# A change to a kernel

A Trainium2 kernel in Tile for eight cores. Each change is traced through the code before it is run; then its result is given, and at the end why.

## The inputs

From the reference program:

~~~python
kernel_name = 'mk_seq_preln_d1_jaxref_r4_f11473'
~~~

The reference program's inputs, by name, type and shape, before any split over the cores:

~~~text
L0_attn_x: bfloat16 [4, 1024, 256]
L0_attn_Wq: bfloat16 [256, 256]
L0_attn_bq: bfloat16 [256]
L0_attn_Wk: bfloat16 [256, 64]
L0_attn_bk: bfloat16 [64]
L0_attn_Wv: bfloat16 [256, 64]
L0_attn_bv: bfloat16 [64]
L0_attn_Wc: bfloat16 [64, 64]
L0_attn_We: bfloat16 [64, 64]
L0_attn_Wo: bfloat16 [256, 256]
L0_attn_bo: bfloat16 [256]
L0_attn_gamma: bfloat16 [256]
L0_attn_beta: bfloat16 [256]
L0_ffn_W_r: bfloat16 [256, 256]
L0_ffn_W_k: bfloat16 [256, 256]
L0_ffn_W_v: bfloat16 [256, 256]
L0_ffn_mu_r: bfloat16 [256]
L0_ffn_mu_k: bfloat16 [256]
~~~

## The kernel

This version passes the check below. Parts that the changes do not touch are left out, as marked.

~~~python
import numpy as np
import ml_dtypes
from concourse import mybir
import concourse.bass as bass
from concourse.replica_groups import get_cc_xor_peer_info
BF = mybir.dt.bfloat16
F32 = mybir.dt.float32
ACT = mybir.ActivationFunctionType
ALU = mybir.AluOpType
def input_shard_spec():
    return {"L0_attn_x": (("core_a", "core_b"), "hbm", None)}
def _consts():
    p = np.arange(128)
    cols = []
# ... lines 15 to 30 stand in the diff
    def __init__(self, banks, free):
        self.ops, self.banks, self.free = {}, banks, free
    def op(self, name, eng, dur, deps, fn=None, alloc=None, reads=(), prio=0.0):
        assert name not in self.ops, name
        self.ops[name] = dict(
            name=name, eng=eng, dur=dur, deps=list(deps), fn=fn, alloc=alloc, reads=list(reads), prio=prio
        )
    def order(self):
        ops, lat = self.ops, self.LAT
# ... lines 40 to 52 left out
        fin, free, todo = {}, dict(self.free), dict.fromkeys(ops)
# ... lines 54 to 82 left out
    def emit(self, fill):
        busy = self.free["PE"]
        for t, _, n in self.order():
            o = self.ops[n]
            if o["eng"] == "PE":
                fill(int(max(0.0, t - busy - 0.1) * self.FILL / 0.056))
                busy = t + o["dur"]
            if o["fn"] is not None:
                o["fn"]()
def kernel(tc, ins, outs):
    nc = tc.nc
    out = outs[0]
# ... lines 95 to 107 stand in the diff
    A = lambda n: 0.05 + n / 1200
    M = lambda *ns: sum(max(0.03, 0.003 + n * 0.00045) for n in ns)
    with contextlib.ExitStack() as st:
        pool = st.enter_context(tc.sbuf_pool(name="sb", bufs=1))
        psp = st.enter_context(tc.psum_pool(name="ps", bufs=7))
        psw = st.enter_context(tc.psum_pool(name="psw", bufs=1))
        def sb(shape, name, dt=BF):
            return pool.tile(shape, dt, name=name)
# ... lines 116 to 123 stand in the diff
        wkv = sb([128, 2, 128], "wkv")
        wc = sb([64, 64], "wc")
        we = sb([64, 64], "we")
        wq = sb([128, 2, 256], "wq")
        wo6 = sb([128, 3, 2, 256], "wo6")
        wo = sb([128, 3, 256], "wo")
# ... lines 130 to 136 stand in the diff
        ones = sb([128, 256], "ones")
        qbd = sb([128, 16, 2, 2, 32], "qbd")
        vbd = sb([128, 16, 4, 17], "vbd")
        mbd = sb([128, 128], "mbd")
# ... lines 141 to 147 stand in the diff
        def C(name):
            a, b = coff[name]
            return cst[:, a:b]
        eng = mybir.EngineType
        st.enter_context(tc.manual_schedule(engines={eng.PE, eng.Activation, eng.DVE, eng.Pool, eng.SP}))
        ld, la = nc.sync.dma_start, S.dma_start
        ld(out=xt[:, 2:4, :], in_=xv[:, 2:4, :])
        la(out=xt[:, 0:2, :], in_=xv[:, 0:2, :])
        ld(out=cst[:], in_=cdram[:, :])
        G.dma_start(out=wc[:], in_=I["attn_Wc"][:, :])
# ... lines 158 to 185 stand in the diff
                    out=wo[jj * 64 : jj * 64 + 64, jh, :],
# ... lines 187 to 216 stand in the diff
            )
        def rstd(rs, var):
            G.tensor_scalar_add(rs[:], var, 1e-5)
            G.tensor_tensor(out=rs[:], in0=rs[:], in1=mhalf[:, 0 : rs.shape[1]], op=ALU.pow)
        xn = sb([128, 4, 256], "xn")
        xnT = sb([128, 2, 512], "xnT")
        pstiles = {}
        def ln1(pr):
            stt, mv, rs = ln_tiles(2, f"a{pr}")
            def stats():
                for i in range(2):
                    V.bn_stats(out=stt[:, i, :], in_=xt[:, 2 * pr + i, :])
                for i in range(2):
                    V.bn_aggr(out=mv[:, i, :], in_=stt[:, i, :])
            op(f"st{pr}", "DVE", 0.9, [f"x{pr}"], stats)
            op(f"rs{pr}", "Pool", 0.94, [f"st{pr}"], lambda: rstd(rs, mv[:, :, 1]))
            for i in range(2):
                def norm(i=i, T=2 * pr + i):
                    V.tensor_scalar(
                        out=xn[:, T, :], in0=xt[:, T, :], scalar1=mv[:, i, 0:1], scalar2=rs[:, i : i + 1],
                        op0=ALU.subtract, op1=ALU.mult,
                    )
                op(f"xn{2*pr+i}", "DVE", 0.256, [f"rs{pr}"], norm)
            def tr():
                pt = pstiles["pt", pr] = ps("pt", (128, 2, 256), BF)
                for i in range(2):
# ... lines 243 to 249 stand in the diff
            )
        for pr in (1, 0):
# ... lines 252 to 259 stand in the diff
            pw = pstiles["pw"] = ps("pw", (128, 1024), BF)
# ... lines 261 to 279 stand in the diff
        op("pm", "PE", 0.08, ["wcT", "wc"], f, alloc="pm")
        op("mbd0", "ACT", 0.104, ["pm"], lambda: S.copy(out=mbd[0:64, 0:64], in_=pstiles["pm"][0:64, 0:64]), reads=["pm"])
        op("mbd1", "DVE", 0.135, ["pm"], lambda: V.tensor_copy(
            mbd[64:128, 64:128], pstiles["pm"][64:128, 0:64]), reads=["pm"])
        def f():
            pk = pstiles["pk"] = ps("pk")
            for k in range(2):
                P.matmul(pk[:, k * 128 : k * 128 + 128], lhsT=wkvT[:, k, :], rhs=mbd[:], start=True, stop=True)
        op("pk", "PE", M(128, 128), ["mbd0", "mbd1", "wkvT"], f, alloc="pk")
# ... lines 289 to 295 stand in the diff
            wk2[:], pstiles["pk"][:, 0:256].rearrange("p (k n) -> p k n", k=2)[:, :, 0:64].unsqueeze(2).to_broadcast([128, 2, 2, 64])),
            reads=["pk"])
        op("rbv", "ACT", 0.11, ["pkb"], lambda: S.copy(
            out=rowz[0:1, 320:384], in_=pstiles["pkb"][0:1, 64:128]), reads=["pkb"])
        op("rbk", "DVE", 0.135, ["pkb"], lambda: V.tensor_scalar_add(
            rowz[0:1, 256:320], pstiles["pkb"][0:1, 0:64], 1.0), reads=["pkb"])
        op("bk2", "DVE", 0.2, ["pkb"], lambda: V.tensor_scalar_add(
            bk2[0:1, :, :], pstiles["pkb"][0:1, 0:64].unsqueeze(1).to_broadcast([1, 2, 64]), 1.0), reads=["pkb"])
        repm = sb([128, 4, 4, 32], "repm")
        op("repm", "Pool", 0.55, ["cst"], lambda: G.tensor_copy(
            repm[:], ident.rearrange("p (m s) -> p m s", m=4).unsqueeze(2).to_broadcast([128, 4, 4, 32])))
        wq_v = wq[:].rearrange("p k (g jh jj f) -> p k jh jj g f", g=4, jh=2, jj=2)
# ... lines 308 to 310 left out
                op(f"wqp{k}{jh}", "Pool", 0.23, ["wq"], lambda k=k, jh=jh: G.tensor_copy(wqp[:, k, jh], wq_v[:, k, jh]))
        def f():
            for jh in range(2):
                G.tensor_copy(
                    rowz[0:1, jh * 128 : jh * 128 + 128].rearrange("p (jj g f) -> p jj g f", jj=2, g=4),
                    bqr[:].rearrange("p (g jh jj f) -> p jh jj g f", g=4, jh=2, jj=2)[:, jh],
                )
# ... lines 318 to 320 left out
        def kv(pr):
            e = sb([128, 2, 64], f"ke{pr}")
            def f():
                pkv = pstiles["pkv", pr] = ps("pkv", (128, 2, 128))
                for i in range(2):
                    T = 2 * pr + i
                    for k in range(2):
                        P.matmul(
                            pkv[:, i, :], lhsT=xnT[:, k, T * 128 : T * 128 + 128], rhs=wkvp[:, k, :], start=k == 0, stop=False
                        )
                    P.matmul(pkv[:, i, :], lhsT=ones[:, 0:128], rhs=rowz[:, 256:384], start=False, stop=True)
            op(f"kv{pr}", "PE", M(*[128] * 6), [f"xnT{pr}", "wkvp", "rbv", "rbk"], f, alloc=f"pkv{pr}")
            t2 = slice(2 * pr, 2 * pr + 2)
            op(f"kve{pr}", "ACT", 0.25, [f"kv{pr}"], lambda: S.activation(
                out=e[:], in_=pstiles["pkv", pr][:, :, 0:64], func=ACT.Exp, bias=mone[:]), reads=[f"pkv{pr}"], prio=3)
            op(f"kvv{pr}", "ACT", 0.158, [f"kv{pr}"], lambda: S.copy(
                out=vfull[:, t2, :, 0:16], in_=pstiles["pkv", pr][:, :, 64:128].rearrange("p t (g d) -> p t g d", g=4)),
                reads=[f"pkv{pr}"], prio=3)
            op(f"kvm{pr}", "DVE", 0.1, [f"kve{pr}"], lambda: V.tensor_scalar_min(e[:], e[:], 1.0), prio=3)
            def f():
                for i in range(2):
                    V.tensor_tensor(
                        out=kfm[:, 2 * pr + i].rearrange("p (g x) -> p g x", x=144)[:, :, 0:128].rearrange(
                            "p g (j y) -> p g j y", y=64)[:, :, :, 0:16],
                        in0=e[:, i].rearrange("p (g f) -> p g f", g=4).unsqueeze(2).to_broadcast([128, 4, 2, 16]),
                        in1=pstiles["pkv", pr][:, i, 0:64].rearrange("p (g f) -> p g f", g=4).unsqueeze(2).to_broadcast(
# ... lines 347 to 357 stand in the diff
                for g in range(4):
                    P.matmul(
# ... lines 360 to 389 stand in the diff
            e = sb([128, 256], f"kte{pr}")
            def f():
                pkT = pstiles["pkT", pr] = ps("pkT")
                for k in range(2):
                    P.matmul(
                        pkT[:, 0:256], lhsT=wk2[:, k].rearrange("p a b -> p (a b)"), rhs=xnT[:, k, cs], start=k == 0, stop=False
                    )
                P.matmul(pkT[:, 0:256], lhsT=bk2[:].rearrange("p a b -> p (a b)"), rhs=ones[:], start=False, stop=True)
            op(f"kT{pr}", "PE", M(*[256] * 3), [f"xnT{pr}", "wk2", "bk2"], f, alloc=f"pkT{pr}")
            op(f"kTe{pr}", "ACT", 0.35, [f"kT{pr}"], lambda: S.activation(
                out=e[:], in_=pstiles["pkT", pr][:, 0:256], func=ACT.Exp, bias=mone[:]), reads=[f"pkT{pr}"])
            op(f"kd{pr}", "DVE", D(256), [f"kTe{pr}"], lambda: V.scalar_tensor_tensor(
                out=kd[:, c8, :].rearrange("p a b -> p (a b)"), in0=e[:], scalar=1.0, in1=pstiles["pkT", pr][:, 0:256],
                op0=ALU.min, op1=ALU.max), reads=[f"pkT{pr}"])
            op(f"kbd{pr}", "DVE", D2(1024), [f"kd{pr}"], lambda: V.tensor_tensor(
                out=kbd[:, c8], in0=kd[:, c8].unsqueeze(2).to_broadcast([128, 8, 4, 32]),
                in1=C("kmask").rearrange("p (g s) -> p g s", g=4).unsqueeze(1).to_broadcast([128, 8, 4, 32]), op=ALU.mult))
            qe = sb([128, 2, 256], f"qe{pr}")
            qr = sb([128, 2, 256], f"qr{pr}")
            def f():
                pq = pstiles["pq", pr] = ps("pq", (128, 2, 256))
                for jh in range(2):
                    for k in range(2):
                        P.matmul(
                            pq[:, jh, :], lhsT=wqp[:, k, jh].rearrange("p a b c -> p (a b c)"), rhs=xnT[:, k, cs],
                            start=k == 0, stop=False,
                        )
                    P.matmul(
                        pq[:, jh, :], lhsT=rowz[:, jh * 128 : jh * 128 + 128], rhs=ones[:], start=False, stop=True
                    )
            op(f"q{pr}", "PE", M(*[256] * 6), [f"xnT{pr}", "rbq"] + [f"wqp{k}{j}" for k in range(2) for j in range(2)], f,
               alloc=f"pq{pr}")
# ... lines 422 to 425 left out
            op(f"qm{pr}", "DVE", 0.2, [f"qe{pr}"], lambda: V.tensor_scalar_min(qe[:], qe[:], 1.0))
            for jj in range(2):
                def f(jj=jj):
                    h = slice(jj * 64, jj * 64 + 64)
                    V.tensor_tensor(
                        out=qbd[h, c8, jj], in0=qe[h].rearrange("p j (c t) -> p c j t", c=8),
                        in1=qr[h].rearrange("p j (c t) -> p c j t", c=8), op=ALU.add,
                    )
                op(f"qb{pr}{jj}", "DVE", 0.335, [f"qm{pr}", f"qr{pr}"], f)
            def f():
                pv = pstiles["pv", pr] = ps("pv", (128, 2, 4, 64))
                for m in range(4):
                    P.matmul(
                        pv[:, :, m, :], lhsT=repm[:, m].rearrange("p a b -> p (a b)"),
                        rhs=vfull[:, 2 * pr : 2 * pr + 2, :, 0:16], start=True, stop=True,
                    )
            op(f"pv{pr}", "PE", M(*[128] * 4), [f"kvv{pr}", "repm"], f, alloc=f"pv{pr}")
            for gg in range(4):
                def f(gg=gg):
                    h = slice(32 * gg, 32 * gg + 32)
                    S.copy(
# ... lines 447 to 453 stand in the diff
            return qbd[:, c].rearrange("p a b c -> p (a b c)")
        xb = sb([128, 4, 256], "xb")
        for T in range(4):
            op(f"xb{T}", "Pool", 0.62, ["bet", f"x{T//2}"], lambda T=T: G.tensor_tensor(
                out=xb[:, T, :], in0=xt[:, T, :], in1=bet[:], op=ALU.add), prio=-4)
            op(f"onz{T}", "Pool", 0.17, [], lambda T=T: (G.memset(ons[T][:, 0:1, :], 0.0), G.memset(ons[T][:, 5:6, :], 0.0)))
        wsum = sb([128, 3], "wsum", F32)
# ... lines 461 to 478 stand in the diff
            wT[n] = sb([128, 2, 256], f"wT_{n}")
            def f(n=n):
                pwf = pstiles["pwf", n] = ps("pwf", (128, 2, 2, 128), BF)
# ... lines 482 to 488 stand in the diff
                    S.mul(out=wT[n][:], in_=src, mul=0.5)
# ... lines 490 to 503 stand in the diff
        wdeps = {n: [f"w{d}{n}{kc}" for d in ("cols", "omc") for kc in range(2)] for n in ("r", "k")}
        ssb = sb([128, 4, 4, 68], "ssb")
        oT = sb([128, 2, 512], "oT")
        a_sb = sb([128, 16, 128], "a_sb")
        x2 = sb([128, 4, 256], "x2")
        x2T = sb([128, 2, 513], "x2T")
        hal = sb([128, 2], "hal")
        of = out[:, :, :].rearrange("b s d -> (b s) d").rearrange("(r t p) d -> p t r d", r=8, t=4)
        def attn(T, pri):
            pr = T // 2
            def f():
                sc = pstiles["sc", T] = ps("sc", (128, 4, 128))
                P.matmul(
                    sc[:], lhsT=ident, rhs=C("causal").unsqueeze(1).to_broadcast([128, 4, 128]), start=True, stop=False
                )
                for i in range(4):
                    c = 4 * T + i
                    P.matmul(
                        sc[:, i, :], lhsT=kbd[:, c].rearrange("p a b -> p (a b)"), rhs=qchunk(c), start=False, stop=i == 3
                    )
# ... lines 524 to 550 stand in the diff
            op(f"om{T}", "DVE", 0.335, [f"rc{T}", f"onz{T}"], lambda: V.tensor_tensor(
                out=on[:, 1:5, :].rearrange("p c (g d) -> p c g d", g=4),
                in0=pstiles["po", T][:, :, :, 0:16],
                in1=rc[:].unsqueeze(3).to_broadcast([128, 4, 4, 16]), op=ALU.mult), reads=[f"po{T}"], prio=pri)
            def f():
                pt = pstiles["pto", T] = ps("pto", (128, 5, 128), BF)
                for i in range(5):
                    P.transpose(pt[:, i, :], on[:, i : i + 2, :].rearrange("p w d -> p (w d)"), ident)
            op(f"tro{T}", "PE", M(*[128] * 5), [f"om{T}"], f, alloc=f"pto{T}", prio=pri)
            for jj in range(2):
                def f(jj=jj):
                    h = slice(jj * 64, jj * 64 + 64)
                    S.copy(
                        out=oT[h, :, T * 128 : T * 128 + 128].rearrange("p j (c t) -> p c j t", c=4),
                        in_=pstiles["pto", T][h, 1 - jj : 5 - jj].rearrange("p c (a j t) -> p c a j t", a=2, j=2)[:, :, jj],
                    )
# ... lines 567 to 585 stand in the diff
            op(f"sq{T}", "ACT", 0.3, [f"y{T}"], lambda: S.activation(
                out=sq[:], in_=pstiles["py", T][:, 0, :], func=ACT.Square, scale=1.0 / 16, accum_out=var[:]),
                reads=[f"py{T}"], prio=pri)
            op(f"rsy{T}", "Pool", 0.78, [f"sq{T}"], lambda: rstd(rs, var[:]), prio=pri)
            op(f"x2{T}", "DVE", 0.396, [f"rsy{T}", f"xb{T}"], lambda: V.scalar_tensor_tensor(
                out=x2[:, T, :], in0=pstiles["py", T][:, 1, :], scalar=rs[:, 0:1], in1=xb[:, T, :], op0=ALU.mult, op1=ALU.add),
                reads=[f"py{T}"], prio=pri)
            stt2, mv2, rs2 = ln_tiles(1, f"f{T}")
            xf = sb([128, 256], f"xf{T}")
            op(f"bnf{T}", "DVE", 0.335, [f"x2{T}"], lambda: V.bn_stats(out=stt2[:, 0, :], in_=x2[:, T, :]), prio=pri)
            op(f"agf{T}", "DVE", 0.075, [f"bnf{T}"], lambda: V.bn_aggr(out=mv2[:, 0, :], in_=stt2[:, 0, :]), prio=pri)
            op(f"rsf{T}", "Pool", 0.78, [f"agf{T}"], lambda: rstd(rs2, mv2[:, :, 1]), prio=pri)
            op(f"xf{T}", "DVE", 0.256, [f"rsf{T}"], lambda: V.tensor_scalar(
                out=xf[:], in0=x2[:, T, :], scalar1=mv2[:, 0, 0:1], scalar2=rs2[:, 0:1], op0=ALU.subtract, op1=ALU.mult), prio=pri)
            def f():
                pt2 = pstiles["pt2", T] = ps("pt2", (128, 2, 128), BF)
                for k in range(2):
                    P.transpose(pt2[:, k, :], xf[:, k * 128 : k * 128 + 128], ident)
            op(f"trx{T}", "PE", M(128, 128), [f"xf{T}"], f, alloc=f"pt2{T}", prio=pri)
            op(f"x2T{T}", "ACT", 0.264, [f"trx{T}"], lambda: S.copy(
                out=x2T[:, :, 1 + T * 128 : 129 + T * 128], in_=pstiles["pt2", T][:]), reads=[f"pt2{T}"], prio=pri)
            if T == 3:
# ... lines 608 to 622 stand in the diff
            xd = [f"x2T{T}", "halo" if T == 0 else f"x2T{T-1}"]
            def f():
                pkk = pstiles["pkk", T] = ps("pkk", (128, 2, 128))
                for dc in range(2):
                    ds = slice(dc * 128, dc * 128 + 128)
                    for i, (w, a) in enumerate(
                        ((wcur["k"][:, 0, ds], cur[0]), (wcur["k"][:, 1, ds], cur[1]),
                         (wprv["k"][:, 0, ds], prv[0]), (wprv["k"][:, 1, ds], prv[1]))
                    ):
                        P.matmul(pkk[:, dc, :], lhsT=w, rhs=a, start=i == 0, stop=i == 3)
            op(f"fk{T}", "PE", M(*[128] * 8), xd + wdeps["k"], f, alloc=f"pkk{T}", prio=pri)
            def f():
                prr = pstiles["prr", T] = ps("prr", (128, 256))
                for i, (w, a) in enumerate(
                    ((wcur["r"][:, 0], cur[0]), (wcur["r"][:, 1], cur[1]), (wprv["r"][:, 0], prv[0]), (wprv["r"][:, 1], prv[1]))
                ):
                    P.matmul(prr[:], lhsT=a, rhs=w, start=i == 0, stop=i == 3)
# ... lines 640 to 644 left out
            ot = every[T][:, 0, :]
            op(f"kr{T}", "ACT", 0.264, [f"fk{T}"], lambda: S.activation(
                out=kr[:], in_=pstiles["pkk", T][:], func=ACT.Relu), reads=[f"pkk{T}"], prio=pri)
            op(f"ka{T}", "DVE", 0.2, [f"kr{T}"], lambda: V.tensor_mul(ka[:], kr[:], kr[:]), prio=pri)
            op(f"th{T}", "ACT", 0.264, [f"fr{T}"], lambda: S.activation(
                out=th[:], in_=pstiles["prr", T][:], func=ACT.Tanh, scale=0.5), reads=[f"prr{T}"], prio=pri)
            def f():
                pvv = pstiles["pvv", T] = ps("pvv", (128, 256))
                for k in range(2):
                    P.matmul(pvv[:], lhsT=ka[:, k, :], rhs=wT["v"][:, k, :], start=k == 0, stop=k == 1)
            op(f"fv{T}", "PE", M(256, 256), [f"ka{T}", "wTv"], f, alloc=f"pvv{T}", prio=pri)
            op(f"g{T}", "DVE", 0.335, [f"fv{T}", f"th{T}"], lambda: V.scalar_tensor_tensor(
                out=g[:], in0=th[:], scalar=1.0, in1=pstiles["pvv", T][:], op0=ALU.add, op1=ALU.mult), reads=[f"pvv{T}"], prio=pri)
            op(f"ot{T}", "DVE", 0.2, [f"g{T}"], lambda: V.tensor_add(ot, g[:], x2[:, T, :]), prio=pri)
        for i, T in enumerate((3, 0, 1, 2)):
# ... lines 660 to 665 stand in the diff
                P.matmul(warm[:], lhsT=mbd0[:], rhs=mbd0[:], start=True, stop=True)
        gr.emit(fill)
        for arm in tc.SwitchCoreId([eng.Pool, eng.SP]):
            first = arm.logical - arm.logical % 8
            if arm.logical != first:
                to = get_cc_xor_peer_info(arm.logical, arm.logical % 8, node_id_4=arm.node_id_4)
                for T in range(4):
                    cc.remote_dma(
                        every[T][:, arm.logical % 8, :], every[T][:, 0, :], remote_sem=cc.sems[2 + T],
                        pid=to.peer_pid, routing_id=to.peer_routing_id, dma_engine_mask=to.peer_dma_mask,
                    )
            else:
                inc = sum(
                    get_cc_xor_peer_info(first + r, r, node_id_4=arm.node_id_4).peer_dma_mask.bit_count() for r in range(1, 8)
                )
                for T in range(4):
                    cc.wait_inc(cc.sems[2 + T], inc, acquire=[every[T][:, 1:8, :]])
                    nc.sync.dma_start(out=of[:, T], in_=every[T][:])
~~~

## The check

Each version is built for the chip and then run in the instruction-level simulator with its race detector on. The run must end, and the outputs must be finite and agree with the reference within bounds. A version can fail by a data race, a semaphore race, a deadlock, NaN or inf, wrong values, a read of memory that it has not written, or a refusal by the build. The simulator fills memory that was never written with NaN and refuses most reads of bytes that still belong to an earlier tile. Tile gives a tile its slot at its first write; tiles of one tag take their slots in the order in which the code first writes them, while other ready work may be reordered; a deadlock over slots is found when the kernel is built. The race detector takes semaphore waits and drains, with what follows from them, as order. Queue order serves between TensorE's matmuls and transposes, except in the row-tile case below; on another engine it does not order a compute instruction's write after an earlier compute instruction's read, whatever the distance. It also counts as data races, when nothing orders them, two engines on one PSUM bank and 32-partition quadrant, reads included; two matmuls from different row tiles of one tiling mode into one bank and quadrant; and two Pool instructions in which different Q7 cores both read or both write the same 16 partitions, the cores being counted from each operand's start partition. A wait on an engine's compute instruction covers its earlier compute instructions. Most reads of SBUF or PSUM bytes last written under another tensor's name are refused, padding included.

## Change 1, to the kernel above

~~~diff
--- before.py
+++ after.py
@@ -15,16 +15,20 @@
     ident = np.eye(128)
     causal = np.where((p[None, :] % 32) >= (p[:, None] % 32), 0.0, -1e30)
     kmask = ((p[:, None] // 16) % 4 == (np.arange(128)[None, :] // 32)).astype(np.float64)
-    flag = np.broadcast_to((np.arange(8) % 2)[None, :], (128, 8)).astype(np.float64)
     eps = np.zeros((128, 16))
     eps[0] = np.float64(np.float32(1e-6).astype(ml_dtypes.bfloat16))
     eps[1] = np.float64((np.float32(1e-6) - np.float32(eps[0, 0])).astype(ml_dtypes.bfloat16))
-    parts = dict(eps=eps, ident=ident, causal=causal, kmask=kmask, flag=flag)
+    parts = dict(eps=eps, ident=ident, causal=causal, kmask=kmask, )
     off, n = {}, 0
     for k, v in parts.items():
         off[k] = (n, n + v.shape[1])
         n += v.shape[1]
     return np.concatenate(list(parts.values()), axis=1).astype(ml_dtypes.bfloat16), off
+def _vbd_start():
+    a = np.zeros((4, 32, 16, 4, 17))
+    for g in range(4):
+        a[g, :, :, g, 16] = 1.0
+    return a.reshape(128, 1088).astype(ml_dtypes.bfloat16)
 class Graph:
     LAT = 0.18
     FILL = 0.6
@@ -95,13 +99,13 @@
     x = ins["L0_attn_x"]
     I = {k[3:]: v for k, v in ins.items()}
     carr, coff = _consts()
+    vdram, zdram = nc.inline_tensor(_vbd_start(), name="vstart"), nc.inline_tensor(np.zeros(2304, ml_dtypes.bfloat16), name="zeros")
     cdram = nc.inline_tensor(carr, name="consts")
     groups = [list(range(8))]
     V, S, G, P = nc.vector, nc.scalar, nc.gpsimd, nc.tensor
-    pid_v = V.partition_id()
     import contextlib
     PRI = 2.0
-    gr = Graph(banks=7, free=dict(PE=1.0, DVE=2.5, ACT=4.1, Pool=3.6))
+    gr = Graph(banks=7, free=dict(PE=0.5, DVE=1.9, ACT=2.2, Pool=2.3))
     op = gr.op
     D = lambda n: 0.065 + n / 960
     D2 = lambda n: 0.065 + n / 1920
@@ -116,8 +120,8 @@
         def ps(name, shape=(128, 512), dt=F32, tag="ps"):
             return psp.tile(list(shape), dt, name=name, tag=tag)
         every = [sb([128, 8, 256], f"every{i}") for i in range(4)]
-        st_ext = sb([128, 9, 68], "st_ext")
-        halo_ext = sb([128, 9, 2], "halo_ext")
+        st_ext = sb([128, 68], "st_ext")
+        halo_ext = sb([128, 2], "halo_ext")
         cst = sb([128, carr.shape[1]], "cst")
         xt = sb([128, 4, 256], "xt")
         xv = x[0].rearrange("(t p) d -> p t d", p=128)
@@ -130,7 +134,6 @@
         gam = sb([128, 256], "gam")
         bet = sb([128, 256], "bet")
         rowz = sb([128, 640], "rowz")
-        rows = sb([5, 128], "rows")
         bqr = sb([1, 256], "bqr")
         wf = {n: sb([128, 2, 256], f"wf_{n}") for n in ("r", "k", "v")}
         row1 = lambda a: a.rearrange("(o n) -> o n", o=1)
@@ -141,7 +144,6 @@
         mbd0 = sb([128, 128], "mbd0")
         bk2 = sb([128, 2, 64], "bk2")
         vfull = sb([128, 4, 4, 17], "vfull")
-        vtok = sb([128, 4, 4, 4, 17], "vtok")
         kfm = sb([128, 4, 576], "kfm")
         ons = [sb([128, 6, 64], f"on{T}") for T in range(4)]
         ident = cst[:, coff["ident"][0] : coff["ident"][1]]
@@ -158,28 +160,29 @@
         G.dma_start(out=we[:], in_=I["attn_We"][:, :])
         ld(out=wkv[:, :, 0:64], in_=I["attn_Wk"].rearrange("(k p) n -> p k n", p=128))
         ld(out=wkv[:, :, 64:128], in_=I["attn_Wv"].rearrange("(k p) n -> p k n", p=128))
+        colv = lambda a: a.rearrange("(p o) -> p o", o=1)
+        bkvT = sb([128, 1], "bkvT")
+        mub = sb([128, 4], "mub")
+        ld(out=bkvT[0:64, :], in_=colv(I["attn_bk"][:]))
+        ld(out=bkvT[64:128, :], in_=colv(I["attn_bv"][:]))
         ld(out=wq[:], in_=I["attn_Wq"].rearrange("(k p) n -> p k n", p=128))
         S.preload_act_table(ACT.Exp)
         V.memset(mbd0[:], 0.0)
         V.memset(rowz[:], 0.0)
-        S.copy(out=kfm[:], in_=rowz[:, 0:576].unsqueeze(1).to_broadcast([128, 4, 576]))
         V.memset(mbd[:], 0.0)
         V.memset(bk2[:], 0.0)
         V.memset(qbd[:], 0.0)
-        V.memset(vbd[:].rearrange("p c g d -> p (c g d)"), 0.0)
-        for gg in range(4):
-            V.memset(vbd[32 * gg : 32 * gg + 32, :, gg, 16], 1.0)
         mhalf = sb([128, 2], "mhalf", F32)
         mone = sb([128, 1], "mone", F32)
+        G.memset(st_ext[:], 0.0)
+        G.memset(halo_ext[:], 0.0)
         G.memset(mhalf[:], -0.5)
         G.memset(mone[:], -1.0)
-        G.dma_start(out=rows[0:1, 0:64], in_=row1(I["attn_bk"][:]))
-        G.dma_start(out=rows[0:1, 64:128], in_=row1(I["attn_bv"][:]))
         G.memset(ones[:], 1.0)
         G.memset(vfull[:], 1.0)
         ld(out=bqr[:], in_=row1(I["attn_bq"][:]))
-        for n in ("r", "k", "v"):
-            ld(out=wf[n][:], in_=I[f"ffn_W_{n}"].rearrange("(k p) n -> p k n", p=128))
+        ld(out=kfm[:].rearrange("p t x -> p (t x)"), in_=zdram[:].partition_broadcast(128))
+        ld(out=vbd[:].rearrange("p c g d -> p (c g d)"), in_=vdram[:, :])
         for jj in range(2):
             for jh in range(2):
                 ld(
@@ -187,30 +190,24 @@
                     in_=I["attn_Wo"].rearrange("(g jh jj d) n -> jh jj g d n", g=4, jh=2, jj=2)[jh, jj],
                 )
         ld(out=gam[:], in_=I["attn_gamma"][:].partition_broadcast(128))
+        ld(out=wo[0:1, 2, :], in_=row1(I["attn_bo"][:]))
         ld(out=bet[:], in_=I["attn_beta"][:].partition_broadcast(128))
+        for n in ("r", "k", "v"):
+            ld(out=wf[n][:], in_=I[f"ffn_W_{n}"].rearrange("(k p) n -> p k n", p=128))
+        ld(out=mub[:, 0:2], in_=I["ffn_mu_r"][:].rearrange("(k p) -> p k", k=2))
+        ld(out=mub[:, 2:4], in_=I["ffn_mu_k"][:].rearrange("(k p) -> p k", k=2))
         cc = st.enter_context(
             tc.collective(
                 replica_groups=groups,
-                shared_outs=[st_ext[:, 1:9, :], halo_ext[:, 1:9, :]] + [e[:] for e in every],
+                shared_outs=[st_ext[:], halo_ext[:]] + [e[:] for e in every],
                 sems=6,
             )
         )
         for n, t in dict(
-            x1=2.45, x0=3.0, cst=3.6, wc=3.4, wkv=5.0, rows=4.5, wq=5.4, bq=5.8, wf_r=10.0, wf_k=10.0, wf_v=10.0,
-            wo=10.0, gam=10.0, bet=10.0,
+            x1=2.25, x0=2.7, cst=3.1, wc=3.3, wkv=3.6, rows=4.6, wq=5.0, bq=5.4, zk=6.5, vbdz=7.5, wo=9.0, gam=9.5, bo=10.0,
+            bet=10.5, wf_r=11.0, wf_k=11.5, wf_v=12.0, mu=13.0,
         ).items():
             op(n, "X" + n, t, [])
-        def f():
-            G.memset(wo[:, 2, :], 0.0)
-            G.dma_start(out=wo[0:1, 2, :], in_=row1(I["attn_bo"][:]))
-        op("bo_", "Pool", 0.75, ["rs0"], f)
-        op("bo", "Xbo", 2.2, ["bo_"])
-        def f():
-            G.dma_start(out=rows[1:3, :], in_=I["ffn_mu_r"][:].rearrange("(k p) -> k p", k=2))
-            G.dma_start(out=rows[3:5, :], in_=I["ffn_mu_k"][:].rearrange("(k p) -> k p", k=2))
-        f()
-        op("vtokz", "Pool", 0.94, [], lambda: G.memset(vtok[:].rearrange("p t m g d -> p (t m g d)"), 0.0))
-        op("extz", "Pool", 0.12, [], lambda: (G.memset(st_ext[:, 0, :], 0.0), G.memset(halo_ext[:, 0, :], 0.0)))
         def ln_tiles(n, tag):
             return (
                 sb([128, n, 6], f"st_{tag}", F32), sb([128, n, 2], f"mv_{tag}", F32), sb([128, n], f"rs_{tag}", F32),
@@ -243,7 +240,7 @@
                     T = 2 * pr + i
                     for k in range(2):
                         P.transpose(pt[:, k, i * 128 : i * 128 + 128], xn[:, T, k * 128 : k * 128 + 128], ident)
-            op(f"tx{pr}", "PE", 0.45, ["cst", f"xn{2*pr}", f"xn{2*pr+1}"], tr, alloc=f"pt{pr}")
+            op(f"tx{pr}", "PE", 0.25, ["cst", f"xn{2*pr}", f"xn{2*pr+1}"], tr, alloc=f"pt{pr}")
             op(
                 f"xnT{pr}", "ACT", 0.478, [f"tx{pr}"],
                 lambda: S.copy(out=xnT[:, :, pr * 256 : pr * 256 + 256], in_=pstiles["pt", pr][:]), reads=[f"pt{pr}"],
@@ -252,8 +249,7 @@
             ln1(pr)
         wcT = sb([64, 2, 64], "wcT")
         wkvT = sb([128, 2, 128], "wkvT")
-        colsb = sb([128, 5], "colsb", F32)
-        bkvT = sb([128, 1], "bkvT")
+        colsb = sb([128, 4], "colsb", F32)
         wkvp = sb([128, 2, 128], "wkvp")
         wk2 = sb([128, 2, 2, 64], "wk2")
         def f():
@@ -261,19 +257,12 @@
             P.transpose(pw[0:64, 0:64], wc[:], ident[0:64, 0:64])
             for k in range(2):
                 P.transpose(pw[:, 128 + k * 128 : 256 + k * 128], wkv[:, k, :], ident)
-        op("tw", "PE", 0.5, ["cst", "wc", "wkv"], f, alloc="pw")
+        op("tw", "PE", 0.3, ["cst", "wc", "wkv"], f, alloc="pw")
         op("wcT", "ACT", 0.158, ["tw"], lambda: S.copy(
             out=wcT[:], in_=pstiles["pw"][0:64, 0:64].unsqueeze(1).to_broadcast([64, 2, 64])), reads=["pw"])
-        op("wkvT", "DVE", 0.335, ["tw"], lambda: V.tensor_copy(
+        op("wkvT", "DVE", 0.2, ["tw"], lambda: V.tensor_copy(
             wkvT[:], pstiles["pw"][:, 128:384].rearrange("p (k n) -> p k n", k=2)), reads=["pw"])
-        def f():
-            pw = pstiles["prw"] = ps("prw", (128, 8), BF)
-            P.transpose(pw[:, 0:5], rows[:], ident[0:5, 0:5])
-        op("trow", "PE", 0.12, ["cst", "rows"], f, alloc="prw")
-        def f():
-            S.copy(out=colsb[:], in_=pstiles["prw"][:, 0:5])
-            S.copy(out=bkvT[:], in_=pstiles["prw"][:, 0:1])
-        op("cols", "ACT", 0.12, ["trow"], f, reads=["prw"])
+        op("cols", "ACT", 0.06, ["mu"], lambda: S.copy(out=colsb[:], in_=mub[:]))
         def f():
             pm = pstiles["pm"] = ps("pm")
             P.matmul(pm[:, 0:64], lhsT=wcT[:].rearrange("p a b -> p (a b)"), rhs=we[:], start=True, stop=True)
@@ -289,7 +278,7 @@
         def f():
             pk = pstiles["pkb"] = ps("pkb", (128, 128))
             P.matmul(pk[0:1, :], lhsT=bkvT[:], rhs=mbd[:], start=True, stop=True)
-        op("pkb", "PE", 0.2, ["mbd0", "mbd1", "cols"], f, alloc="pkb")
+        op("pkb", "PE", 0.2, ["mbd0", "mbd1", "rows"], f, alloc="pkb")
         op("wkvp", "ACT", 0.264, ["pk"], lambda: S.copy(
             out=wkvp[:], in_=pstiles["pk"][:, 0:256].rearrange("p (k n) -> p k n", k=2)), reads=["pk"])
         op("wk2", "DVE", 0.335, ["pk"], lambda: V.tensor_copy(
@@ -347,11 +336,10 @@
                             [128, 4, 2, 16]),
                         op=ALU.max,
                     )
-            op(f"kf{pr}", "DVE", 0.4, [f"kvm{pr}"], f, reads=[f"pkv{pr}"], prio=3)
+            op(f"kf{pr}", "DVE", 0.4, [f"kvm{pr}", "zk"], f, reads=[f"pkv{pr}"], prio=3)
         for pr in (1, 0):
             kv(pr)
         pre = sb([128, 4, 68], "pre")
-        base = sb([128, 4, 68], "base")
         def f():
             pst = pstiles["pst"] = ps("pst", (128, 4, 4, 17))
             for U in range(4):
@@ -360,30 +348,24 @@
                         pst[:, U:4, g, :], lhsT=kfm[:, U, 128 * g : 128 * g + 128],
                         rhs=vfull[:, U, g, :].unsqueeze(1).to_broadcast([128, 4 - U, 17]), start=U == 0 and g == 0, stop=U == 3 and g == 3,
                     )
-        op("pst", "PE", 16 * 0.08, ["kf0", "kf1", "kvv0", "kvv1"], f, alloc="pst", prio=3)
+        op("pst", "PE", 0.45, ["kf0", "kf1", "kvv0", "kvv1"], f, alloc="pst", prio=3)
         op("pre", "DVE", 0.35, ["pst"], lambda: V.tensor_copy(
             pre[:], pstiles["pst"][:].rearrange("p t g d -> p t (g d)")), reads=["pst"], prio=3)
+        def to_second_half(dst, src, sem):
+            for arm in tc.SwitchCoreId([eng.Pool]):
+                to = get_cc_xor_peer_info(arm.logical, 1, node_id_4=arm.node_id_4)
+                if arm.logical % 2 == 0:
+                    cc.remote_dma(
+                        dst, src, remote_sem=sem, pid=to.peer_pid, routing_id=to.peer_routing_id,
+                        dma_engine_mask=to.peer_dma_mask,
+                    )
+                else:
+                    back = get_cc_xor_peer_info(arm.logical - 1, 1, node_id_4=arm.node_id_4)
+                    cc.wait_inc(sem, back.peer_dma_mask.bit_count(), acquire=[dst])
         def f():
-            inc = cc.remote_dma_broadcast_einops(
-                st_ext[:, 1:9, :], pre[:, 3, :], remote_sem=cc.sems[0], repeat="R p f -> S p R f"
-            )
-            cc.wait_inc(cc.sems[0], inc, acquire=[st_ext[:, 1:9, :]])
-        op("send0", "Pool", 0.1, ["pre", "extz"], f, prio=3)
-        op("recv0", "XR0", 2.3, ["send0"])
-        def f():
-            prev = st_ext[:, bass.ds(pid_v, 1), :]
-            fl = C("flag")[:, bass.ds(pid_v, 1)]
-            V.tensor_scalar(
-                out=base[:, 0, :], in0=prev.rearrange("p a b -> p (a b)"), scalar1=fl, scalar2=None, op0=ALU.mult
-            )
-            V.scalar_tensor_tensor(
-                out=base[:, 1:4, :], in0=prev.to_broadcast([128, 3, 68]), scalar=fl, in1=pre[:, 0:3, :],
-                op0=ALU.mult, op1=ALU.add,
-            )
-        op("base", "DVE", 0.5, ["recv0"], f, prio=3)
-        for m in range(1, 4):
-            op(f"vtok{m}", "Pool", 0.35, ["kvv0", "kvv1", "vtokz"], lambda m=m: G.tensor_copy(
-                vtok[0 : 32 * m, :, m], vfull[0 : 32 * m]))
+            to_second_half(st_ext[:], pre[:, 3, :], cc.sems[0])
+        op("send0", "Pool", 0.15, ["pre"], f, prio=3)
+        op("recv0", "XR0", 1.9, ["send0"])
         def feats(pr):
             cs = slice(pr * 256, pr * 256 + 256)
             c8 = slice(8 * pr, 8 * pr + 8)
@@ -447,7 +429,7 @@
                         out=vbd[h, c8, gg, 0:16],
                         in_=pstiles["pv", pr][h].rearrange("p a b c -> p (a b) c")[:, :, 16 * gg : 16 * gg + 16],
                     )
-                op(f"vbd{pr}{gg}", "ACT", 0.158, [f"pv{pr}"], f, reads=[f"pv{pr}"])
+                op(f"vbd{pr}{gg}", "ACT", 0.158, [f"pv{pr}", "vbdz"], f, reads=[f"pv{pr}"])
         for pr in (1, 0):
             feats(pr)
         def qchunk(c):
@@ -461,18 +443,22 @@
         junk = sb([128, 256], "junk")
         idg = sb([128, 2, 2, 128], "idg")
         for j in range(3):
-            op(f"wsum{j}", "ACT", 0.3, ["bo" if j == 2 else "wo"], lambda j=j: S.activation(
-                out=junk[:], in_=wo[:, j, :], func=ACT.Identity, scale=-1.0 / 256, accum_out=wsum[:, j : j + 1]), prio=-2)
-            op(f"woc{j}", "DVE", 0.196, [f"wsum{j}"], lambda j=j: V.tensor_scalar(
-                out=wo6[:, j, 0, :], in0=wo[:, j, :], scalar1=wsum[:, j : j + 1], scalar2=None, op0=ALU.add), prio=-2)
-            op(f"wog{j}", "Pool", 0.62, [f"woc{j}", "gam"], lambda j=j: G.tensor_tensor(
-                out=wo6[:, j, 1, :], in0=wo6[:, j, 0, :], in1=gam[:], op=ALU.mult), prio=-2)
+            rows = slice(0, 1 if j == 2 else 128)
+            op(f"wsum{j}", "ACT", 0.3, ["bo" if j == 2 else "wo"], lambda j=j, rows=rows: S.activation(
+                out=junk[rows], in_=wo[rows, j, :], func=ACT.Identity, scale=-1.0 / 256, accum_out=wsum[rows, j : j + 1]), prio=-2)
+            op(f"woc{j}", "DVE", 0.196, [f"wsum{j}"], lambda j=j, rows=rows: V.tensor_scalar(
+                out=wo6[rows, j, 0, :], in0=wo[rows, j, :], scalar1=wsum[rows, j : j + 1], scalar2=None, op0=ALU.add), prio=-2)
+        op("wog", "DVE", 0.335, ["woc0", "woc1", "gam"], lambda: V.tensor_tensor(
+            out=wo6[:, 0:2, 1, :], in0=wo6[:, 0:2, 0, :], in1=gam[:].unsqueeze(1).to_broadcast([128, 2, 256]), op=ALU.mult), prio=-2)
+        op("wog2", "DVE", 0.2, ["woc2", "gam"], lambda: V.tensor_tensor(
+            out=wo6[0:1, 2, 1, :], in0=wo6[0:1, 2, 0, :], in1=gam[0:1, :], op=ALU.mult), prio=-2)
         op("idg0", "Pool", 0.3, ["cst"], lambda: G.tensor_copy(
             idg[:, :, 0, :], ident.unsqueeze(1).to_broadcast([128, 2, 128])), prio=-2)
-        op("idg1", "Pool", 0.62, ["idg0", "gam"], lambda: G.tensor_tensor(
-            out=idg[:, :, 1, :], in0=idg[:, :, 0, :], in1=gam[:].rearrange("p (k n) -> p k n", k=2), op=ALU.mult), prio=-2)
+        op("idg1", "DVE", 0.2, ["cst", "gam"], lambda: V.tensor_tensor(
+            out=idg[:, :, 1, :], in0=ident.unsqueeze(1).to_broadcast([128, 2, 128]),
+            in1=gam[:].rearrange("p (k n) -> p k n", k=2), op=ALU.mult), prio=-2)
         wT, wcur, wprv = {}, {}, {}
-        omc = sb([128, 5], "omc", F32)
+        omc = sb([128, 4], "omc", F32)
         op("omc", "DVE", 0.075, ["cols"], lambda: V.tensor_scalar(
             out=omc[:], in0=colsb[:], scalar1=-1.0, scalar2=1.0, op0=ALU.mult, op1=ALU.add), prio=-4)
         for n in ("r", "k", "v"):
@@ -482,7 +468,7 @@
                 for kc in range(2):
                     for dc in range(2):
                         P.transpose(pwf[:, kc, dc, :], wf[n][:, dc, kc * 128 : kc * 128 + 128], ident)
-            op(f"tw{n}", "PE", 0.4, ["cst", f"wf_{n}"], f, alloc=f"pwf{n}", prio=-4)
+            op(f"tw{n}", "PE", 0.27, ["cst", f"wf_{n}"], f, alloc=f"pwf{n}", prio=-4)
             def f(n=n):
                 src = pstiles["pwf", n][:].rearrange("p a b c -> p a (b c)")
                 if n == "v":
@@ -490,14 +476,15 @@
                 else:
                     S.copy(out=wT[n][:], in_=src)
             op(f"wT{n}", "ACT", 0.478, [f"tw{n}"], f, reads=[f"pwf{n}"], prio=-4)
-        for n, o in (("r", 1), ("k", 3)):
+        for n, o in (("r", 0), ("k", 2)):
             wcur[n] = sb([128, 2, 256], f"wcur_{n}")
             wprv[n] = sb([128, 2, 256], f"wprv_{n}")
             for kc in range(2):
                 for w, cn, d in ((wcur, colsb, "cols"), (wprv, omc, "omc")):
+                    onp = n == "r" and d == "omc"
                     op(
-                        f"w{d}{n}{kc}", "DVE" if n == "k" else "Pool", 0.196 if n == "k" else 0.9, [f"wT{n}", d],
-                        lambda w=w, cn=cn, n=n, kc=kc, o=o: (V if n == "k" else G).tensor_scalar(
+                        f"w{d}{n}{kc}", "Pool" if onp else "DVE", 0.9 if onp else 0.196, [f"wT{n}", d],
+                        lambda w=w, cn=cn, n=n, kc=kc, o=o, onp=onp: (G if onp else V).tensor_scalar(
                             out=w[n][:, kc, :], in0=wT[n][:, kc, :], scalar1=cn[:, o + kc : o + kc + 1], scalar2=None,
                             op0=ALU.mult), prio=-4,
                     )
@@ -524,27 +511,42 @@
             op(f"sc{T}", "PE", M(512, 128, 128, 128, 128), [f"kbd{pr}", f"qb{pr}0", f"qb{pr}1", "cst"], f, alloc=f"sc{T}", prio=pri)
             op(f"rel{T}", "ACT", 0.478, [f"sc{T}"], lambda: S.activation(
                 out=a_sb[:, 4 * T : 4 * T + 4, :], in_=pstiles["sc", T][:], func=ACT.Relu), reads=[f"sc{T}"], prio=pri)
+            m0 = int(T == 0)
             def f():
                 pss = pstiles["pss", T] = ps("pss", (128, 4, 4, 17))
-                for g in range(4):
-                    P.matmul(
-                        pss[:, :, g, :], lhsT=kfm[:, T, 128 * g : 128 * g + 128], rhs=vtok[:, T, :, g, :], start=g == 0, stop=False
-                    )
-            op(f"ssA{T}", "PE", 4 * 0.08, ["pst", "vtok1", "vtok2", "vtok3"], f, alloc=f"pss{T}", prio=pri)
-            op(f"ssB{T}", "PE", M(272), ["base", f"ssA{T}"], lambda: P.matmul(
-                pstiles["pss", T][:].rearrange("p m g d -> p m (g d)"), lhsT=ident,
-                rhs=base[:, T, :].unsqueeze(1).to_broadcast([128, 4, 68]), start=False, stop=True), prio=pri)
-            op(f"ss{T}", "ACT", 0.28, [f"ssB{T}"], lambda: S.copy(
-                out=ssb[:, T], in_=pstiles["pss", T][:].rearrange("p m g d -> p m (g d)")), reads=[f"pss{T}"], prio=pri)
+                if T:
+                    P.matmul(
+                        pss[:].rearrange("p m g d -> p m (g d)"), lhsT=ident,
+                        rhs=pre[:, T - 1, :].unsqueeze(1).to_broadcast([128, 4, 68]), start=True, stop=False,
+                    )
+                for u in range(3):
+                    r = slice(32 * u, 32 * u + 32)
+                    for g in range(4):
+                        P.matmul(
+                            pss[:, u + 1 : 4, g, :], lhsT=kfm[r, T, 128 * g : 128 * g + 128],
+                            rhs=vfull[r, T, g, :].unsqueeze(1).to_broadcast([32, 3 - u, 17]),
+                            start=T == 0 and u == 0 and g == 0, stop=u == 2 and g == 3,
+                        )
+            op(f"ss_{T}", "PE", M(272, *[17] * 12), ["pst"] + ["pre"] * (T > 0), f, alloc=f"pss{T}", prio=pri)
+            op(f"ss{T}", "ACT", 0.28, [f"ss_{T}"], lambda: S.copy(
+                out=ssb[:, T, m0:4], in_=pstiles["pss", T][:, m0:4].rearrange("p m g d -> p m (g d)")), reads=[f"pss{T}"], prio=pri)
             def f():
                 po = pstiles["po", T] = ps("po", (128, 4, 4, 17))
                 pof = po[:].rearrange("p c g d -> p c (g d)")
                 for i in range(4):
                     c = 4 * T + i
-                    P.matmul(pof[:, i, :], lhsT=a_sb[:, c, :], rhs=vbd[:, c].rearrange("p g d -> p (g d)"), start=True, stop=False)
-                    P.matmul(pof[:, i, :], lhsT=qchunk(c), rhs=ssb[:, T, i, :], start=False, stop=False)
-                    P.matmul(po[:, i, :, 16], lhsT=ones[:, 0:128], rhs=C("eps")[:, 0:4], start=False, stop=True)
-            op(f"num{T}", "PE", M(*[68, 68, 4] * 4), [f"ss{T}", f"rel{T}"] + [f"vbd{pr}{g}" for g in range(4)], f, alloc=f"po{T}", prio=pri)
+                    P.matmul(pof[:, i, :], lhsT=a_sb[:, c, :], rhs=vbd[:, c].rearrange("p g d -> p (g d)"), start=i == 0, stop=False)
+                    if i >= m0:
+                        P.matmul(pof[:, i, :], lhsT=qchunk(c), rhs=ssb[:, T, i, :], start=False, stop=False)
+                P.matmul(
+                    po[:, :, :, 16], lhsT=ones[:, 0:128], rhs=C("eps").rearrange("p (c g) -> p c g", c=4), start=False, stop=False
+                )
+            op(f"numA{T}", "PE", M(*[68, 68] * 4, 16), [f"ss{T}", f"rel{T}"] + [f"vbd{pr}{g}" for g in range(4)], f, alloc=f"po{T}", prio=pri)
+            def f():
+                pof = pstiles["po", T][:].rearrange("p c g d -> p c (g d)")
+                for i in range(4):
+                    P.matmul(pof[:, i, :], lhsT=qchunk(4 * T + i), rhs=st_ext[:], start=False, stop=i == 3)
+            op(f"num{T}", "PE", M(*[68] * 4), [f"numA{T}", "recv0"], f, prio=pri)
             rc = sb([128, 4, 4], f"rc{T}", F32)
             on = ons[T]
             op(f"rc{T}", "DVE", 0.165, [f"num{T}"], lambda: V.reciprocal(out=rc[:], in_=pstiles["po", T][:, :, :, 16]), prio=pri)
@@ -567,19 +569,19 @@
                 op(f"oT{T}{jj}", "ACT", 0.264, [f"tro{T}"], f, reads=[f"pto{T}"], prio=pri)
             def f():
                 py = pstiles["py", T] = ps("py", (128, 2, 256))
-                P.matmul(py[:], lhsT=ones[:, 0:128], rhs=wo6[:, 2], start=True, stop=False)
+                P.matmul(py[:], lhsT=ones[0:1, 0:128], rhs=wo6[0:1, 2], start=True, stop=False)
                 for k in range(2):
                     P.matmul(
                         py[:, :, k * 128 : k * 128 + 128], lhsT=xnT[:, k, T * 128 : T * 128 + 128], rhs=idg[:, k],
                         start=False, stop=False,
                     )
-            op(f"yA{T}", "PE", M(512, 256, 256), [f"om{T}", "wog2", "idg1", f"xnT{pr}"], f, alloc=f"py{T}", prio=pri)
+            op(f"yA{T}", "PE", M(512, 256, 256), [f"om{T}", "wog2", "idg0", "idg1", f"xnT{pr}"], f, alloc=f"py{T}", prio=pri)
             def f():
                 for jh in range(2):
                     P.matmul(
                         pstiles["py", T][:], lhsT=oT[:, jh, T * 128 : T * 128 + 128], rhs=wo6[:, jh], start=False, stop=jh == 1
                     )
-            op(f"y{T}", "PE", M(512, 512), [f"yA{T}", f"oT{T}0", f"oT{T}1", "wog0", "wog1"], f, prio=pri)
+            op(f"y{T}", "PE", M(512, 512), [f"yA{T}", f"oT{T}0", f"oT{T}1", "wog"], f, prio=pri)
             var = sb([128, 1], f"vy{T}", F32)
             rs = sb([128, 1], f"rsy{T}", F32)
             sq = sb([128, 256], f"sq{T}")
@@ -608,15 +610,10 @@
                 op("hal", "ACT", 0.055, [f"trx{T}"], lambda: S.copy(out=hal[:], in_=pstiles["pt2", T][:, :, 127]),
                    reads=[f"pt2{T}"], prio=pri + 2)
                 def f():
-                    inc = cc.remote_dma_broadcast_einops(
-                        halo_ext[:, 1:9, :], hal[:], remote_sem=cc.sems[1], repeat="R p f -> S p R f"
-                    )
-                    cc.wait_inc(cc.sems[1], inc, acquire=[halo_ext[:, 1:9, :]])
-                op("send1", "Pool", 0.1, ["hal"], f, prio=pri + 2)
-                op("recv1", "XR1", 2.3, ["send1"])
-                op("halo", "DVE", 0.13, ["recv1"], lambda: V.tensor_scalar(
-                    out=x2T[:, :, 0], in0=halo_ext[:, bass.ds(pid_v, 1), :].rearrange("p a b -> p (a b)"),
-                    scalar1=C("flag")[:, bass.ds(pid_v, 1)], scalar2=None, op0=ALU.mult))
+                    to_second_half(halo_ext[:], hal[:], cc.sems[1])
+                op("send1", "Pool", 0.15, ["hal"], f, prio=pri + 2)
+                op("recv1", "XR1", 1.9, ["send1"])
+                op("halo", "DVE", 0.08, ["recv1"], lambda: V.tensor_copy(x2T[:, :, 0], halo_ext[:]))
         def ffn(T, pri):
             cur = [x2T[:, k, 1 + T * 128 : 129 + T * 128] for k in range(2)]
             prv = [x2T[:, k, T * 128 : 128 + T * 128] for k in range(2)]
@@ -660,6 +657,9 @@
             attn(T, PRI * (3 - i))
         for i, T in enumerate((0, 1, 2, 3)):
             ffn(T, PRI * (3 - i))
+        for T in range(4):
+            op(f"p2p{T}", f"XP{T}", 3.05, [f"ot{T}"])
+            op(f"store{T}", "XS", 1.456, [f"p2p{T}"])
         warm = psw.tile([128, 128], F32, name="warm")
         def fill(n):
             for _ in range(n):
~~~

### Trace

1. Hunks in order.
 - Constants: `flag` dropped; `_vbd_start` added; inline tensors `vdram`, `zdram`; `pid_v` dropped; new `free` times.
 - `st_ext` becomes [128, 68] and `halo_ext` [128, 2]; `rows` and `vtok` are dropped.
 - Loads: `bkvT` and `mub` by DMA, `kfm` and `vbd` initialised by DMA, two Pool memsets added, `wo[0:1, 2, :]` by SP, `wf` loads moved later; `shared_outs` changed.
 - `tw`, `cols`, `colsb` (4 columns), `pkb` dependencies; `prw` PSUM tile gone.
 - `kf`, `pst`, `pre`; `to_second_half` replaces the broadcast; `base` and `vtok{m}` gone.
 - `vbd` dependency; `wsum`/`woc`/`wog` restricted to row 0 for j=2; `idg1`; `omc`; column offsets 0 and 2.
 - `pss` rebuilt from 32-row matmuls; `po` split into `numA` and `num`; `py` with one row; halo by point-to-point; placeholder `p2p`/`store` ops.

2. Constants. The kept names `eps`, `ident`, `causal`, `kmask` still have entries in `off`. Every printed reader of `C("flag")` is removed. `_vbd_start` sets `a[g, :, :, g, 16] = 1.0` with shape (4, 32, 16, 4, 17), which is 128 x 1088; the old memsets put 1.0 at partitions 32g..32g+31, group g, element 16. These are the same bytes, and 16*4*17 = 1088 matches `vbd`.

3. Who writes each new operand? `bkvT` receives partitions 0..63 and 64..127 from `attn_bk` and `attn_bv`. `mub` columns 0:2 and 2:4 come from `mu_r` and `mu_k`, viewed as p k. `colsb` copies four columns, and the readers use `o + kc` with o = 0 or 2, so 0..3. Written before read; closed by `ld(out=mub[:, 2:4], ...)`.

4. Is the unwritten part of `wo[:, 2]` read now? The memset is gone, so rows 1..127 of slot 2 hold NaN. `wsum2` uses `rows` = 0:1, `woc2` the same, `wog2` uses `wo6[0:1, 2, ...]`, and `wog` takes `0:2` in dimension 1, not slot 2. The `py` matmul takes `ones[0:1, 0:128]` and `wo6[0:1, 2]`, with K = 1. No reader reaches row 1, so no NaN enters here.

5. `kfm` is zeroed by a DMA of 2304 elements per partition, and 4*576 = 2304. `kf` then overwrites some bytes through V. Tile tracks that write-after-write on one tensor, and the emission order puts the DMA first. `vbd` goes likewise, with ScalarE writing columns 0:16 afterwards.

6. The exchange. On even cores `cc.remote_dma(dst, src, ...)` goes to the xor-1 peer; on odd cores `cc.wait_inc(sem, back.peer_dma_mask.bit_count(), acquire=[dst])`. Core 0 sends to core 1, core 6 to core 7. Even cores never receive, so `st_ext` keeps the value of `G.memset(st_ext[:], 0.0)`, which replaces multiplication by the flag. The sender's mask is the one counted, since `back` is computed from `arm.logical - 1`. Even cores wait for nothing, so no cycle forms. Memsets stand before `tc.collective` is entered; the internals of that entry are not printed.

7. `pst` is unchanged in operands: lhsT is all 128 partitions. Its prefix sum gives `pre[:, U]` as the sum through tile U, and `pss` for T adds `pre[:, T - 1, :]`. With `st_ext` added in `num`, the algebra equals the former `base` plus local prefix.

8. `pss`, run by hand. For T = 0: the `if T` matmul is skipped. u = 0: `r` = 0:32, lhsT `kfm[0:32, 0, 128g:128g+128]`, K = 32, M = 128, output `pss[:, 1:4, g, :]`, for g = 0..3. u = 1: `r` = 32:64, output `pss[:, 2:4, g, :]`. u = 2: `r` = 64:96, output `pss[:, 3:4, g, :]`. The tile is 4*4*17 = 272 fp32 = 1088 bytes, a single 2 KiB bank, and each output covers partitions 0..127, thus all four quadrants.
 As to the flags, `start` only at u = 0, g = 0 clears the bank's bits; later groups find clear bits and overwrite, then u = 1 adds to columns 2 and 3. Column 0 is not written for T = 0, and the copy reads `m0:4` = 1:4. Numerically this holds in program order.

9. Does program order hold between those matmuls? The Trainium skill's TensorE page says the row tile follows from where lhsT and rhs start in SBUF. Starts 0, 32 and 64 with K = 32 give three different row tiles, (0,0), (32,0) and (64,0), all in the 32-row by 128-column mode. The PSUM page states that different row tiles may not access one bank at the same time, that software must synchronise them, and that a conflict yields a collision or silently wrong sums.
 The transition is direct: u = 0, g = 3 writes `pss[:, 1:4, 3, :]` from rows 0:32, and the next instruction u = 1, g = 0 writes `pss[:, 2:4, 0, :]` from rows 32:64. No other PE instruction, no semaphore and no wait is printed between them, as they sit in one `f`. Both touch the same bank and quadrants. The stated queue order does not serve across row tiles.

10. Could something order them anyway? For T = 1 the identity matmul (K = 128) comes first, in another mode, but it precedes u = 0 and separates nothing among u = 0, 1, 2. The next reader, `ss{T}`, waits on the last matmul, after the conflict. Automatic dependency handling gives two TensorE instructions queue order only. The same pattern repeats for T = 1, 2, 3. The finding stands: an unordered pair in one bank and quadrant, on every core.

11. Remaining places. `po`: i = 0 starts and clears the bank, i = 1..3 overwrite clear columns, `qchunk` adds; for T = 0, i = 0 the local-state matmul is skipped in accord with `m0`. The eps matmul writes `po[:, :, :, 16]`, 16 columns from 16 eps columns. All have K = 128. In `py` a K = 1 matmul at partition 0 precedes K = 128 ones; the modes differ and there is only one small row tile. `idg1` no longer reads `idg0`, and `yA` names both. The halo copy `x2T[:, :, 0]` from `halo_ext` is [128, 2] to [128, 2]. Space shrinks through `vtok`, `base` and the ext buffers.

12. Weighing. The build has no printed reason to refuse: 32-row operands start at 0, 32 and 64, which are legal tile positions. Values in program order appear right. The `pss` matmuls from row tiles 0, 32 and 64 into one bank are unordered whatever the schedule, so the race detector should be the first to object, with a data race.

Verdict before the run: it fails with a data race (chance of passing: 6 in 100).

### Result

The version failed with a data race.

~~~text
concourse.bass_interp.WorkerRaceCondition: Worker process crashed during simulation: 1 (exit code 1), 2 (exit code 1), 3 (exit code 1), 4 (exit code 1), 5 (exit code 1), 6 (exit code 1), 7 (exit code 1), 8 (exit code 1)
Worker 1 raised bass_rust.PsumBankConflict: PSUM bank conflict (core 0): PE WRITE(pss_1008) and the earlier PE WRITE(pss_1008) both use PSUM bank 4, partitions 0-31, and nothing orders them: the earlier instruction is PE instruction #266 and engine PE is only synchronized with PE instructions through #238. PSUM collision: two Tensor Engine matmuls from different row tiles (stationary operands at SBUF partitions 0 and 32, tiling mode 32x128) write the same PSUM bank quadrant (partitions 0-127 and 0-127) without ordering. The PE array runs different row tiles of one tiling mode concurrently; on  [cut]
Prior Instruction I-1013 :  PE Matmult out=[dt.float32@pss_1008_set+119:[[272, 128], [68, 3], [1, 17]]] in=[dt.bfloat16@vfull_130_set+255:[[272, 32], [0, 3], [1, 17]], dt.bfloat16@kfm_131_set+2112:[[2304, 32], [1, 128]]] start_tensor_calc=False stop_tensor_calc=False tile_size=(32, 128) tile_position=(0, 0) ldweights=False  layer=timed_kernel
Current Instruction I-1014 :  PE Matmult out=[dt.float32@pss_1008_set+136:[[272, 128], [68, 2], [1, 17]]] in=[dt.bfloat16@vfull_130_set+8908:[[272, 32], [0, 2], [1, 17]], dt.bfloat16@kfm_131_set+75456:[[2304, 32], [1, 128]]] start_tensor_calc=False stop_tensor_calc=False tile_size=(32, 128) tile_position=(32, 0) ldweights=False  layer=timed_kernel
Prior Instruction Traceback:
File "kernel.py", line 667, in kernel
gr.emit(fill)
File "kernel.py", line 95, in emit
o["fn"]()
File "kernel.py", line 525, in f
P.matmul(
~~~

## Trying a fix

Step 9 found it: I-1013 is `u = 0`, `g = 3` at tile position (0, 0), and I-1014 is `u = 1`, `g = 0` at (32, 0), both into bank 4. A repair needs one row-tile start for all local sums; prefixes from partition 0 give the same sums.

~~~diff
--- before.py
+++ after.py
@@ -521,9 +521,9 @@
                     )
                 for u in range(3):
-                    r = slice(32 * u, 32 * u + 32)
+                    r = slice(0, 32 * u + 32)
                     for g in range(4):
                         P.matmul(
-                            pss[:, u + 1 : 4, g, :], lhsT=kfm[r, T, 128 * g : 128 * g + 128],
-                            rhs=vfull[r, T, g, :].unsqueeze(1).to_broadcast([32, 3 - u, 17]),
+                            pss[:, u + 1, g, :], lhsT=kfm[r, T, 128 * g : 128 * g + 128],
+                            rhs=vfull[r, T, g, :],
                             start=T == 0 and u == 0 and g == 0, stop=u == 2 and g == 3,
                         )
~~~

Chunk `u + 1` now sums partitions 0 to 32u+31 in one matmul, K being 32, 64 or 96, always from partition 0, so no two row tiles of one mode meet. The first `start` clears the bank for T = 0 and the other columns are overwritten; otherwise they add to `pre`. The new risks are the 96-row operand and the mode changes. The rewritten exchange, with its memset in a shared buffer, may hide a second fault. Chance of passing: 84 in 100.

The patched version passed the check.

The pass confirms that the local sums in `pss` need no order between row tiles once every operand starts at partition 0; the patched version was not run on a chip. The patch cures the fault and adds no wait. It gives up the 32-row slices, so rows of earlier chunks are read again. One start partition is one repair and not the only one, as "A repair needs one row-tile start" would have it: a PSUM tile of its own for each row tile, or a wait between the row tiles, would also remove the conflict. `vtok` stays gone, and the printed code shows no second place to mend.

## Why change 1 failed

The deciding rule is in the message and on the Trainium skill's PSUM page: the PE array runs different row tiles of one tiling mode concurrently, so software must order their writes to one bank. Before the change the `ssA` matmuls used all 128 rows of `kfm` and `vtok`, so they had no second row tile. The pattern is a hazard on silicon too: that page reports error 1004 at 4 or more columns per matmul, and these write 17 to 51 (not run on a chip).

The trace in hindsight. The forecast was right. Step 9 decided it, and step 10 ruled out any ordering between the two matmuls. Recounted: 4*4*17 = 272 fp32 = 1088 bytes, 16*4*17 = 1088 and 4*576 = 2304 all hold. Step 6 left the internals of `tc.collective` open, and its "Even cores wait for nothing" is inexact. `cc.wait_inc` only declares a count, and later accesses of `dst` wait for it. After the join, a dependent on an even core also waits for the largest count over the arms, but the join itself pads the even arms up to that count, so the conclusion that no cycle forms stands. The patched version keeps that exchange, along with the row-0 handling of `wo6`, so for the check those doubts are settled. The trace named no second fault, and the run of the patched version showed none.

To carry over. When a full-height matmul is split into matmuls on partition slices, check the start partitions of the operands: 32-row slices starting at 0, 32 and 64 are different row tiles of one tiling mode, and their matmuls must not write one PSUM bank and quadrant without ordering.
